# A change to a kernel

A Trainium2 kernel in raw Bass. Each change is traced through the code before it is run; then its result is given, and at the end why.

## The inputs

From the reference program:

~~~python
kernel_name = 'mk_adaln_d1_jaxref_r4_2f674a'
~~~

The reference program's inputs, by name, type and shape:

~~~text
L0_attn_inputs_q: float32 [4, 2048, 256]
L0_attn_Wq: float32 [256, 256]
L0_attn_bq: float32 [256]
L0_attn_Wk: float32 [256, 256]
L0_attn_bk: float32 [256]
L0_attn_Wv: float32 [256, 256]
L0_attn_bv: float32 [256]
L0_attn_Wo: float32 [256, 256]
L0_attn_bo: float32 [256]
L0_ffn_wqkv: float32 [2, 256, 1536]
L0_ffn_q_scale: float32 [2, 64]
L0_ffn_k_scale: float32 [2, 64]
L0_ffn_wo: float32 [2, 512, 256]
L0_ffn_ln_g: float32 [2, 256]
L0_ffn_ln_b: float32 [2, 256]
L0_ffn_w1: float32 [2, 256, 1364]
L0_ffn_b1: float32 [2, 1364]
L0_ffn_w2: float32 [2, 682, 256]
L0_ffn_b2: float32 [2, 256]
L0_c: float32 [4, 256]
L0_wmod: float32 [256, 1536]
~~~

## The kernel

This version passes the check below. Parts that the changes do not touch are left out, as marked.

~~~python
from contextlib import ExitStack, contextmanager
import concourse.bass as bass
from concourse import mybir
ALU = mybir.AluOpType
ACT = mybir.ActivationFunctionType
AXX = mybir.AxisListType.X
F32 = mybir.dt.float32
F32R = mybir.dt.float32r
BF16 = mybir.dt.bfloat16
P = 128
B, S, D = 4, 2048, 256
DC = D // P
# ... lines 13 to 18 left out
H, DH = 8, 64
# ... lines 20 to 43 left out
def setup_program(nc, ctx, dram, keep):
    with ExitStack() as own:
# ... lines 46 to 62 left out
        def _(sp):
            sp.dma_start(c_in[:, :, :], dram["c"]).then_inc(loaded, 16)
            sp.dma_start(wmod[:, :, :], dram["wmod"].rearrange("(c p) n -> p c n", p=P)).then_inc(loaded, 16)
            sp.dma_start(keep["acol"][:, :], dram["acol"]).then_inc(loaded, 16)
            sp.wait_ge(loaded, 48)
# ... lines 68 to 105 left out
        def _(dve):
# ... lines 107 to 116 left out
            for j in (1, 4):
                v = modv[:, j * DC:(j + 1) * DC, :]
                chained(nc.vector.tensor_scalar(v, v, 1.0, None, ALU.add))
            dve.wait_ge(mod_ready, 2)
            chained(nc.vector.tensor_copy(keep["garow"][:, :, :], row_ps[:, :, :]))
            for v, sg in ((keep["garow"][:, :, :], row_sign[:, :, :]), (modv[:, 5 * DC:6 * DC, :], sign[:, :, :])):
                chained(nc.vector.tensor_scalar(sg, v, 0.0, 2.0, ALU.is_ge, ALU.mult))
                chained(nc.vector.tensor_scalar(sg, sg, -1.0, None, ALU.add))
                chained(nc.vector.tensor_tensor(v, v, sg, ALU.mult))
                chained(nc.vector.tensor_scalar(v, v, 0.25, None, ALU.max))
                chained(nc.vector.tensor_tensor(v, v, sg, ALU.mult))
            for g in range(NG):
                chained(nc.vector.tensor_copy(keep["gbg"][:, g, :], modv[:, 5 * DC:6 * DC, g // GPB]))
def linear_attention_program(nc, dram, keep):
    WPB = GPB * TPG
    HPC = P // AD
    with ExitStack() as own:
# ... lines 134 to 188 left out
        names = ("idled w_in wog_set gabo_set ones_set mod1_set mod2_set stat_done mv_done ln_done rstd_done xn_done tx_done hT_done kv_done "
                 "q_done k_set vo_done ek_done ek_cut kf_done eq_done rq_done qT_done acc_done ks_set kvd_done xr_done nd_done den_cut "
                 "rcp_done o_done to_done oT_done y_done x1_done stat2_done mv2_done ln2_done rstd2_done hn_done th_done h0_done").split()
# ... lines 192 to 201 left out
        def _(sp):
            def load_x(b, g):
                sp.dma_start(xt[:, g, :, :], dram["x"][bass.ds(b, 1), g * G:(g + 1) * G, :].rearrange("a (t p) d -> p (a t) d", p=P)).then_inc(x_in[g], 16)
            def store_h0(b, g):
                sp.wait_ge(s["h0_done"], (b * GPB + g + 1) * TPG + SEED)
                sp.dma_start(dram["h0"][bass.ds(b * GPB + g, 1)].rearrange("a p n -> (a p) n"), h0[:, g % 2, :, :].rearrange("p c n -> p (c n)")).then_inc(h0_stored[g % 2], 16)
            def body(b, first, second, more):
                for g in range(GPB):
                    if second:
                        sp.wait_ge(s["x1_done"], ((b - 1) * GPB + g + 1) * TPG)
                        sp.dma_start(dram["x1"][bass.ds(b - 1, 1), g * G:(g + 1) * G, :].rearrange("a (t p) d -> p (a t) d", p=P), xr[:, g, :, :]).then_inc(x1_stored[g], 16)
                        if g > 0:
                            store_h0(b - 1, g - 1)
                    if first and more:
                        sp.wait_ge(s["xn_done"], (b * GPB + g + 1) * TPG)
                        if not second or g > 0:
                            h = g if not second else g - 1
                            sp.wait_ge(s["xr_done"], b * GPB + h + 1)
                            load_x(b + 1, h)
                if second:
                    store_h0(b - 1, GPB - 1)
                    if first and more:
                        sp.wait_ge(s["xr_done"], (b + 1) * GPB)
                        load_x(b + 1, GPB - 1)
            load_x(0, 0)
            for dst, src in ((wq, "Wq"), (wo, "Wo")):
                sp.dma_start(dst[:, :, :], dram[src].rearrange("(c p) n -> p c n", p=P)).then_inc(s["w_in"], 16)
            for j, src in enumerate(("Wk", "Wv")):
                sp.dma_start(wkv[:, :, j * D:(j + 1) * D], dram[src].rearrange("(c p) n -> p c n", p=P)).then_inc(s["w_in"], 16)
            row = lambda src: dram[src].rearrange("(a n) -> a n", a=1).to_broadcast([P, D])
            for j, src in enumerate(("bk", "bv")):
                sp.dma_start(bkv[:, j * D:(j + 1) * D], row(src)).then_inc(s["w_in"], 16)
            sp.dma_start(bo[:, :], row("bo")).then_inc(s["w_in"], 16)
            for g in range(1, GPB):
                load_x(0, g)
            bodies(sp, body)
            for g in range(GPB):
                sp.wait_ge(x1_stored[g], B * 16)
            for r in range(2):
                sp.wait_ge(h0_stored[r], B * GPB // 2 * 16 + SEED)
        @block.gpsimd
        def _(pool):
# ... lines 244 to 247 left out
            nc.gpsimd.tensor_tensor(gabo[:, :, :], garow[:, :, :], bo[:, :].unsqueeze(1).to_broadcast([P, B, D]), ALU.mult).then_inc(s["gabo_set"], 1)
            for b in range(B):
                nc.gpsimd.tensor_tensor(wog[:, b, :, :], wo[:, :, :], garow[:, b, :].unsqueeze(1).to_broadcast([P, DC, D]), ALU.mult).then_inc(s["wog_set"], 1)
            pool.wait_ge(s["gabo_set"], 1)
            def body(b, first, second, more):
                if not first:
                    return
                for g in range(GPB):
# ... lines 256 to 260 left out
                    nc.gpsimd.tensor_tensor(idle2[:, :], idle2[:, :], idle2[:, :], ALU.add).then_inc(s["idled"], 1)
                    nc.gpsimd.tensor_tensor(xr[:, g, :, :], xt[:, g, :, :], gabo[:, bass.ds(b, 1), :].to_broadcast([P, TPG, D]), ALU.add).then_inc(s["xr_done"], 1)
            bodies(pool, body)
        @block.scalar
        def _(act):
            def deviation(done, out_ln, ln_done, out, rstd_done, var, n, count):
                act.wait_ge(done, count)
# ... lines 268 to 279 left out
            def body(b, first, second, more):
                if first:
                    act.wait_ge(s["mod1_set"], b + 1)
                    modulate(b * WPB, 0)
                for w in range(WPB):
# ... lines 285 to 291 left out
                    if first:
# ... lines 293 to 297 left out
                        for fn, dst, done in ((ACT.Exp, eq, "eq_done"), (ACT.Relu, rq, "rq_done")):
                            for c in range(DC):
                                a = nc.scalar.activation(dst[:, w % 2, c, :], qp[:, c, :], fn, bias=acol[:, c:c + 1])
                            a.then_inc(s[done], 1)
                        if t == 2 and (g + 1 < GPB or more):
# ... lines 303 to 324 left out
        def _(pe):
            def turn(dst, src, done):
                for c in range(DC):
                    mm = nc.tensor.transpose(dst[:, c, :], src[:, c * P:(c + 1) * P], ident[:, :])
                mm.then_inc(s[done], 1)
# ... lines 330 to 345 left out
            def body(b, first, second, more):
                if first:
# ... lines 348 to 351 left out
                for w in range(WPB):
                    m, m2 = b * WPB + w, (b - 1) * WPB + w
                    if first:
# ... lines 355 to 365 left out
                    if first:
# ... lines 367 to 383 left out
                    if first:
# ... lines 385 to 401 left out
        def _(dve):
            def statistics(b, g, t):
# ... lines 404 to 408 left out
                nc.vector.tensor_scalar(idle[:, :], idle[:, :], 1.0, None, ALU.mult)
                nc.vector.bn_aggr(mv[:, g % 2, t, :], stats[:, t, :]).then_inc(s["mv_done"], 1)
            def normalise(b, g, t):
# ... lines 412 to 414 left out
                nc.vector.tensor_scalar(xn[:, g % 2, t, :], xt[:, g % GPB, t, :], mv[:, g % 2, t, 0:1], rstd[:, g % 2, t:t + 1],
                                        ALU.subtract, ALU.mult).then_inc(s["xn_done"], 1)
            def normalise2(b, w):
# ... lines 418 to 420 left out
                nc.vector.tensor_scalar(hn[:, g % 2, t, :], xr[:, g, t, :], mv2[:, g % 2, t, 0:1], rstd2[:, g % 2, t:t + 1],
                                        ALU.subtract, ALU.mult).then_inc(s["hn_done"], 1)
            def divide(m, w):
# ... lines 424 to 426 left out
                nc.vector.reciprocal(den[:, :, :], den[:, :, :]).then_inc(s["rcp_done"], 1)
                dve.wait_ge(s["rcp_done"], m + 1)
                nc.vector.tensor_tensor(o[:, w % 2, :].rearrange("p (c h d) -> p c h d", c=DC, d=AD), nd[:, :, 0:P].rearrange("p c (h d) -> p c h d", d=AD),
                                        den[:, :, :].unsqueeze(3).to_broadcast([P, DC, HPC, AD]), ALU.mult).then_inc(s["o_done"], 1)
            def body(b, first, second, more):
                if first:
                    if not isinstance(b, int) or b > 0:
                        dve.wait_ge(s["hT_done"], b * WPB)
                    nc.vector.tensor_scalar(mod1[:, :], modv[:, :, bass.ds(b, 1)].rearrange("p m a -> p (m a)"), 1.0, None, ALU.mult).then_inc(s["mod1_set"], 1)
                if second:
                    dve.wait_ge(s["h0_done"], (b - 1) * WPB + SEED)
                    nc.vector.tensor_scalar(mod2[:, :], modv[:, :, bass.ds(b - 1, 1)].rearrange("p m a -> p (m a)"), 1.0, None, ALU.mult).then_inc(s["mod2_set"], 1)
                    divide((b - 1) * WPB, 0)
                for w in range(WPB):
                    g, t = w // TPG, w % TPG
                    m, m2 = b * WPB + w, (b - 1) * WPB + w
                    if first:
                        dve.wait_ge(s["kv_done"], m + 1)
                        nc.vector.tensor_tensor(kk[:, w % 2, :], kvp[:, 0:D], bkv[:, 0:D], ALU.add).then_inc(s["k_set"], 1)
                        nc.vector.tensor_tensor(vo[:, w % 2, :, 0:P], kvp[:, D:].rearrange("p (c d) -> p c d", c=DC),
                                                bkv[:, D:].rearrange("p (c d) -> p c d", c=DC), ALU.add).then_inc(s["vo_done"], 1)
                    if second and g > 0:
                        normalise2(b, w - TPG)
                    if first:
# ... lines 451 to 453 left out
                        nc.vector.scalar_tensor_tensor(out=kf[:, w % 2, :], in0=kk[:, w % 2, :], scalar=0.0, in1=ek[:, w % 2, :],
                                                       op0=ALU.max, op1=ALU.add).then_inc(s["kf_done"], 1)
                    if second and w + 1 < WPB:
                        divide(m2 + 1, w + 1)
                    if first:
                        dve.wait_ge(s["rq_done"], m + 1)
                        nc.vector.scalar_tensor_tensor(out=qT[:, w, :, :], in0=eq[:, w % 2, :, :], scalar=1.0, in1=rq[:, w % 2, :, :],
                                                       op0=ALU.min, op1=ALU.add).then_inc(s["qT_done"], 1)
                        if g + 1 < GPB or more:
# ... lines 463 to 468 left out
                    if second:
# ... lines 470 to 472 left out
                        nc.vector.tensor_tensor(xr[:, g, t, :], xr[:, g, t, :], y[:, :], ALU.add).then_inc(s["x1_done"], 1)
# ... lines 474 to 476 left out
                        nc.vector.tensor_scalar(idle[:, :], idle[:, :], 1.0, None, ALU.mult)
# ... lines 478 to 481 left out
                if first:
                    dve.wait_ge(s["acc_done"], (b + 1) * WPB)
                    nc.vector.tensor_copy(ksum[:, :], acc[:, :, P]).then_inc(s["ks_set"], 1)
                    nc.vector.tensor_tensor(kvd[:, :, 0:P], acc[:, :, 0:P], blocks[:, :].unsqueeze(1).to_broadcast([P, DC, P]), ALU.mult).then_inc(s["kvd_done"], 1)
                    dve.wait_ge(s["ks_set"], b + 1)
                    for c in range(DC):
                        nc.vector.tensor_scalar(kvd[:, c, P:], blocks[:, 0:P:AD], ksum[:, c:c + 1], None, ALU.mult).then_inc(s["kvd_done"], 1)
# ... lines 489 to 506 left out
def weights_program(nc, layer, dram, keep, weights):
    with ExitStack() as own:
# ... lines 509 to 526 left out
        def _(sp):
            sp.dma_start(col[:, :], dram["cols"][layer]).then_inc(small_in, 16)
            sp.dma_start(weights["qks"][:, :, :], dram["qks"][layer:layer + 1].to_broadcast([P, 4, DH])).then_inc(small_in, 16)
            for c in range(DC):
                sp.dma_start(wqkv[:, c, :], dram["wqkv"][layer][c * P:(c + 1) * P, :]).then_inc(wqkv_in[c], 16)
            sp.dma_start(weights["wo"][:, :, :], dram["wo"][layer].rearrange("(c p) n -> p c n", p=P)).then_inc(small_in, 16)
            sp.wait_ge(small_in, 48)
# ... lines 534 to 550 left out
        def _(pool):
# ... lines 552 to 558 left out
            for c in range(DC):
                nc.gpsimd.tensor_scalar(w1s[:, c], w1[:, c], col[:, LG + c:LG + c + 1], None, ALU.mult).then_inc(scaled, 1)
# ... lines 561 to 571 left out
        def _(dve):
            for n, (w, hi, lo) in enumerate(parts):
                if n == len(parts) - 1:
                    dve.wait_ge(shift_done, 1)
                    nc.vector.tensor_tensor(col[:, B1:B1 + NUP], col[:, B1:B1 + NUP], shift[:, :], ALU.add).then_inc(shifted, 1)
# ... lines 577 to 580 left out
def layer_program(nc, layer, dram, keep, weights):
# ... lines 582 to 584 left out
    UNITS = TPG * ST
    PROJ = 3 * UNITS
    PASSES = ((0, 0), (0, 1), (1, 0))
    with ExitStack() as own:
# ... lines 589 to 602 left out
        v = sb("v", [P, ST, TPG, INNER])
        attn = sb("attn", [P, ST, PAIRS, G])
        qk = sb("qk", [P, 2, 2, H, DH])
        sq = sb("sq", [P, 2 * INNER])
        ss = sb("ss", [P, 2, 2 * H])
        lss = sb("lss", [P, 2 * H])
        rg = sb("rg", [P, 2 * H])
        nt = sb("nt", [P, 2 * H])
        rr = sb("rr", [P, 2, 2 * H])
        q8 = sb("q8", [P, 2, H])
        rot = sb("rot", [P, 2, 2, H, DH])
        qz = sb("qz", [P, 2, H, P])
        mx = sb("mx", [P, 4])
        nb = sb("nb", [P, 2, 4])
        rs = sb("rs", [P, 2, 4])
        ri = sb("ri", [P, 2, 4])
        pr = sb("pr", [P, 2, 4, 2 * P])
        prT = sb("prT", [P, 2, 4 * 2, P])
        rsw = sb("rsw", [P, G])
        act_g = sb("act_g", [P, 2, G])
        hid = sb("hid", [P, 2, 2, G], F32R)
        hn = sb("hn", [P, 2, DC, G], F32R)
        seed = sb("seed", [P, 1 + ST])
        x1 = pr[:, :, :, :].rearrange("p s a n -> p s (a n)").rearrange("p s (t d) -> p s t d", t=TPG)
        rows = prT[:, :, :, :].rearrange("p s a n -> p s (a n)").rearrange("p s (t d) -> p s t d", t=TPG)
        pj = ps("pj", [P, 2, G])
        sc = ps("sc", [P, 2, G])
        pt = ps("pt", [P, 2, G])
        tp = ps("tp", [P, G])
# ... lines 632 to 638 stand in the diff
        x_in = [sem(f"x_in{st}") for st in range(ST)]
        x1_in = [sem(f"x1_in{st}") for st in range(ST)]
        x_halo = [sem(f"x_halo{st}") for st in range(ST)]
        stored = [sem(f"stored{st}") for st in range(ST)]
        SEED = 1
        SEEDED = [s["y_used"]] + stored
        block = own.enter_context(nc.Block())
        ZEROED = 9
        @block.sync
        def _(sp):
            def load_x(i, st):
                sp.dma_start(xin[:, st, :, 1:], source[bass.ds(i + st * STEPS, 1)].rearrange("a p (c n) -> (a p) c n", c=DC)).then_inc(x_in[st], 16)
            def load_tab(i):
# ... lines 652 to 658 stand in the diff
                if last_layer:
                    sp.wait_ge(s["pt_done"], (i + 1) * UNITS * 2)
                    for st in range(ST):
                        sp.dma_start(x1[:, st, :, :], x1_rows[bass.ds(i + st * STEPS, 1)].rearrange("a (t p) d -> p (a t) d", p=P)).then_inc(x1_in[st], 16)
                if more:
                    sp.wait_ge(x_halo[1], i + 1)
                    load_x(i + 1, 1)
            sp.wait_ge(s["zeroed"], ZEROED)
            load_x(0, 0)
            load_tab(0)
            load_x(0, 1)
            with sp.Fori(0, STEPS - 1) as i:
                step(i, True)
            step(STEPS - 1, False)
        @block.gpsimd
        def _(pool):
            z = s["zeroed"]
            nc.gpsimd.memset(xin[:, :, :, 0:1], 0.0).then_inc(z, 1)
            nc.gpsimd.memset(qz[:, :, :, :], 0.0).then_inc(z, 1)
            nc.gpsimd.memset(x2[:, :, :, 0:1], 0.0).then_inc(z, 1)
            nc.gpsimd.memset(kT[:, :, :, TPG - 1, :], 0.0).then_inc(z, 1)
            nc.gpsimd.memset(v[:, :, TPG - 1, :], 0.0).then_inc(z, 1)
            nc.gpsimd.memset(band[:, :, :], 0.0).then_inc(z, 1)
            nc.gpsimd.memset(band0[:, 1:, :, :], 0.0).then_inc(z, 1)
            nc.gpsimd.memset(band0[:, 0, 0, :], 0.0).then_inc(z, 1)
            nc.gpsimd.memset(band0[:, 0, 1, :], BLOCKED).then_inc(z, 1)
            for n, seeded in enumerate(SEEDED):
                nc.gpsimd.memset(seed[:, n:n + 1], 0.0).then_inc(seeded, SEED)
            pool.wait_ge(z, ZEROED)
            for view, pattern, cm in ((band[:, 0, :], [[1, P]], -1), (band[:, 1, :], [[-1, P]], 1),
                                      (band0[:, :, 0, :], [[0, GPB], [-1, P]], 1),
                                      (band0[:, 1:, 1, :], [[0, GPB - 1], [1, P]], -1)):
                nc.gpsimd.affine_select(out=view, in_=view, compare_op=ALU.is_ge, fill=BLOCKED, base=0,
                                        pattern=pattern, channel_multiplier=cm).then_inc(s["bands"], 1)
            def scale_tab(i):
                pool.wait_ge(s["tab_in"], i * 16 + 16)
                nc.gpsimd.tensor_tensor(tab[:, :, :, :], tab[:, :, :, :], qks[:, :, :].unsqueeze(1).to_broadcast([P, TPG, 4, DH]), ALU.mult).then_inc(s["tab_set"], 1)
            def low_x(i, k):
                u, r, st, w = i * UNITS + k, k % 2, k % ST, k // ST
                pool.wait_ge(s["xh_set"], (u + 1) * DC)
# ... lines 699 to 712 stand in the diff
            def norm_p(i, k, h):
                u = i * UNITS + k
                pool.wait_ge(s["rcp_done"], u * 2 + h + 1)
                w = pr[:, h, :, :]
                nc.gpsimd.tensor_tensor(w, w, ri[:, h, :].unsqueeze(2).to_broadcast([P, 4, 2 * P]), ALU.mult).then_inc(s["pn_done"], 1)
            def ahead(i):
# ... lines 719 to 738 stand in the diff
                    ahead(i + 1)
            ahead(0)
            with pool.Fori(0, STEPS - 1) as i:
                step(i, True)
            step(STEPS - 1, False)
        @block.scalar
        def _(act):
            def high_x(i, k):
                u, r, st, w = i * UNITS + k, k % 2, k % ST, k // ST
                if w == 0:
                    act.wait_ge(x_in[st], i * 16 + 16)
                for c in range(DC):
                    o = 1 + w * P - c
                    nc.scalar.activation(xw[:, r, 0, c, :], xin[:, st, c, o:o + P], ACT.Copy).then_inc(s["xh_set"], 1)
            def take(i, k, j):
                u, r, st, w = i * UNITS + k, k % 2, k % ST, k // ST
                act.wait_ge(s["proj_done"], u * 3 + j + 1)
                dst = qk[:, r, j, :, :].rearrange("p h d -> p (h d)") if j < 2 else v[:, st, w, :]
                nc.scalar.activation(dst, pj[:, (3 * k + j) % 2, :], ACT.Copy).then_inc(s["qkv_set"], 1)
            def squares(i, k, first=False):
                u, r = i * UNITS + k, k % 2
                act.wait_ge(s["qkv_set"], u * 3 + 2)
                if not first:
                    act.wait_ge(s["sums_done"], u)
                nc.scalar.activation(sq[:, :], qk[:, r].rearrange("p j h d -> p (j h d)"), ACT.Square).then_inc(s["sq_done"], 1)
            def inverse_norms(i, k):
                u, r = i * UNITS + k, k % 2
                act.wait_ge(s["ss_done"], u + 1)
                nc.scalar.activation(lss[:, :], ss[:, r, :], ACT.Ln, scale=float(2 ** 20)).then_inc(s["ln_done"], 1)
                act.wait_ge(s["ln_done"], u + 1)
                nc.scalar.activation(rg[:, :], lss[:, :], ACT.Exp, scale=-0.5, bias=keep["ln2x10"][:, 0:1]).then_inc(s["rr_done"], 1)
            def softmax(i, k, h):
# ... lines 771 to 773 left out
                for d in range(4):
                    if d % 2 == 0:
                        act.wait_ge(s["nb_done"], (u * 2 + h) * 2 + d // 2 + 1)
# ... lines 777 to 779 left out
                    if d % 2 == 1:
                        e.then_inc(s["exp_done"], 1)
# ... lines 782 to 813 left out
                if c < FULL:
                    out, gate, bias = act_g[:, c % 2, :], HIDDEN_BANKS[c % 3][1], col[:, B1 + FULL + c:B1 + FULL + c + 1]
                else:
                    tail = slice(GATE, GATE + TAIL)
                    out, gate, bias = act_g[0:TAIL, c % 2, :], HIDDEN_BANKS[c % 3][0][tail, :], col[tail, B1 + 2 * FULL:B1 + NUP]
                nc.scalar.activation(out, gate, ACT.Gelu, bias=bias).then_inc(s["gelu_done"], 1)
            def high_hidden(i, st, c):
                m = (i * ST + st) * HC + c
                act.wait_ge(s["prod_done"], m + 1)
                if st > 0 or c >= 2:
                    act.wait_ge(s["w2_done"], m - 1)
                n = P if c < FULL else TAIL
                nc.scalar.activation(hid[0:n, c % 2, 0, :], act_g[0:n, c % 2, :], ACT.Copy).then_inc(s["hh_done"], 1)
            def step(i, more):
                for k in range(UNITS):
                    if k + 2 < UNITS:
                        act.wait_ge(s["proj_done"], (i * UNITS + k + 1) * 3)
                        high_x(i, k + 2)
                    if k > 0:
                        take_pt(i, k - 1, 1)
                    softmax(i, k, 0)
                    if k + 1 < UNITS:
                        take(i, k + 1, 2)
                        inverse_norms(i, k + 1)
                    if k > 0:
                        take_o(i, k - 1)
                    if k + 1 < UNITS:
                        take_pt(i, k, 0)
# ... lines 842 to 848 stand in the diff
                take_pt(i, UNITS - 1, 1)
                take_o(i, UNITS - 1)
                square_centred(i, 0)
                if more:
                    high_x(i + 1, 0)
# ... lines 854 to 860 stand in the diff
                square_centred(i, 1)
                if more:
                    take(i + 1, 0, 2)
                    high_x(i + 1, 1)
                inverse_deviation(i, 1)
                if more:
                    inverse_norms(i + 1, 0)
                for st in range(ST):
                    for c in range(HC):
                        if c > 0:
                            high_hidden(i, st, c - 1)
                        gelu(i, st, c)
                        if st == 0 and c == HC - 1:
                            high_norm(i, 1)
                        if st == 0 and c == 2 and more:
                            take(i + 1, 1, 0)
                            take(i + 1, 1, 1)
                            squares(i + 1, 1)
                    high_hidden(i, st, HC - 1)
                    if st == 1 and more:
                        nc.scalar.preload_act_table_set("natural_log_exp_and_others")
                    if not last_layer:
                        act.wait_ge(s["y_used"], i * ST + st + 1 + SEED)
                        act.dma_start(dram["mid"][bass.ds(i + st * STEPS, 1)].rearrange("a p (c n) -> (a p) c n", c=DC), x2[:, st, :, 1:]).then_inc(stored[st], 16)
                if last_layer:
                    for st in range(ST):
                        n = i * ST + st
                        act.wait_ge(s["rows_set"], n + 1)
# ... lines 889 to 892 left out
            take(0, 0, 0)
            take(0, 0, 1)
            squares(0, 0, first=True)
            take(0, 0, 2)
            high_x(0, 1)
            take(0, 1, 0)
            take(0, 1, 1)
            inverse_norms(0, 0)
            squares(0, 1)
            with act.Fori(0, STEPS - 1) as i:
                step(i, True)
            step(STEPS - 1, False)
            for st in range(ST):
                act.wait_ge(stored[st], STEPS * 16 + SEED)
        @block.tensor
        def _(pe):
            def project(i, k, js, bank_free=True):
                u, r = i * UNITS + k, k % 2
                pe.wait_ge(s["xl_set"], (u + 1) * DC)
                for j in js:
                    if bank_free:
                        pe.wait_ge(s["qkv_set"], u * 3 + j - 1)
                    n = 0
                    for c in range(DC):
                        for a, b in PASSES:
                            mm = nc.tensor.matmul(pj[:, (3 * k + j) % 2, :], xw[:, r, a, c, :], wqkv[:, b, c, j * INNER:(j + 1) * INNER],
                                                  start=(n == 0), stop=(n == DC * 3 - 1))
                            n += 1
# ... lines 921 to 927 stand in the diff
            def turn_k(i, k):
                u = i * UNITS + k
                pe.wait_ge(s["kn_done"], u + 1)
                pe.wait_ge(s["turn_set"], u * 3 + 2)
                turn(1)
            def turn(j):
                for c in range(PAIRS):
                    mm = nc.tensor.transpose(tp[:, c * P:(c + 1) * P], rot[:, 0, j, 2 * c:2 * c + 2, :].rearrange("p h d -> p (h d)"), ident[:, :])
                mm.then_inc(s["turn_done"], 1)
            def scores(i, k, h):
                u, r, st, w = i * UNITS + k, k % 2, k % ST, k // ST
                if h == 0:
                    pe.wait_ge(s["turn_set"], u * 3 + 3)
                for b in range(2):
                    if k > 0 or h > 0:
                        pe.wait_ge(s["exp_done"], (u * 2 + h) * 2 + b - 1)
                    if w > 0:
                        mask = band[:, :, :].unsqueeze(1).to_broadcast([P, 2, 2, P])
                    else:
                        mask = band0[:, bass.ds(i % GPB, 1), :, :].to_broadcast([P, 2, 2, P])
                    nc.tensor.matmul(sc[:, b, :].rearrange("p (a b q) -> p a b q", a=2, b=2), identb[:, :], mask, start=True, stop=False)
                    for d in range(2):
                        hd = 4 * h + 2 * b + d
                        keys = kT[:, st, hd // 2, w - 1:w + 1, :] if w > 0 else kT[:, st, hd // 2, 0:TPG:TPG - 1, :]
                        mm = nc.tensor.matmul(sc[:, b, d * 2 * P:(d + 1) * 2 * P], qz[:, r, hd, :], keys, start=False, stop=(d == 1))
                    mm.then_inc(s["s_done"], 1)
            def turn_p(i, k, h):
                u = i * UNITS + k
                pe.wait_ge(s["pn_done"], u * 2 + h + 1)
# ... lines 957 to 1017 left out
            def step(i, more):
# ... lines 1019 to 1044 left out
                pe.wait_ge(s["turn_set"], (i + 1) * UNITS * 3)
# ... lines 1046 to 1051 left out
                if more:
                    project(i + 1, 0, (0, 1), bank_free=False)
                mean(i, 1)
                if more:
# ... lines 1056 to 1063 left out
                if more:
# ... lines 1065 to 1075 left out
                    if c == 0:
                        down(i, 0, HC - 1)
                    if c == 2:
                        pe.wait_ge(s["y_used"], i * ST + 1 + SEED)
                    if c >= 2 and c < HC - 1:
                        down(i, 1, c - 2)
                if more:
                    pe.wait_ge(s["prod_done"], (i + 1) * ST * HC - 2)
                    turn_q(i + 1, 0)
                down(i, 1, HC - 3)
                down(i, 1, HC - 2)
                if more:
                    turn_k(i + 1, 0)
                if last_layer:
                    pe.wait_ge(s["prod_done"], (i + 1) * ST * HC - 1)
                    finish(i, 0)
                down(i, 1, HC - 1)
                if last_layer:
                    finish(i, 1)
                    pe.wait_ge(s["rows_set"], i * ST + 1)
            pe.wait_ge(s["zeroed"], ZEROED)
            pe.wait_ge(s["bands"], 4)
            project(0, 0, (0, 1), bank_free=False)
            project(0, 0, (2,))
            project(0, 1, (0, 1))
            turn_q(0, 0, first=True)
            turn_k(0, 0)
            with pe.Fori(0, STEPS - 1) as i:
                step(i, True)
# ... lines 1105 to 1111 stand in the diff
                dve.wait_ge(s["qkv_set"], u * 3 + j + 1)
                if not first:
                    dve.wait_ge(s["turn_done"], u * 2 + j - 1)
                nc.vector.tensor_tensor(rot[:, 0, j, :, :], qk[:, r, j], tab[:, w, j, :].unsqueeze(1).to_broadcast([P, H, DH]), ALU.mult)
                hw = DH // 2
# ... lines 1117 to 1123 stand in the diff
                nc.vector.tensor_reduce(ss[:, r, :], sq[:, :].rearrange("p (h d) -> p h d", d=DH), AXX, ALU.add).then_inc(s["sums_done"], 1)
                dve.wait_ge(s["sums_done"], u + 1)
# ... lines 1126 to 1137 stand in the diff
                u, r = i * UNITS + k, k % 2
                dve.wait_ge(s["turn_done"], u * 2 + 1)
                for e in range(2):
                    half = slice(e * DH, (e + 1) * DH)
                    nc.vector.tensor_copy(qz[half, r, e::2, :], tp[half, :].rearrange("p (a q) -> p a q", q=P)).then_inc(s["turn_set"], 1)
            def take_k(i, k):
                u, st, w = i * UNITS + k, k % ST, k // ST
                dve.wait_ge(s["turn_done"], u * 2 + 2)
                nc.vector.tensor_copy(kT[:, st, :, w, :], tp[:, :].rearrange("p (a q) -> p a q", q=P)).then_inc(s["turn_set"], 1)
            def maxima(i, k, h):
                u, r = i * UNITS + k, k % 2
                dve.wait_ge(s["q8_done"], u + 1)
                for b in range(2):
                    n = (u * 2 + h) * 2 + b + 1
                    heads = slice(2 * b, 2 * b + 2)
                    dve.wait_ge(s["s_done"], n)
                    nc.vector.tensor_reduce(mx[:, heads], sc[:, b, :].rearrange("p (d j) -> p d j", j=2 * P), AXX, ALU.max).then_inc(s["mx_done"], 1)
                    dve.wait_ge(s["mx_done"], n)
                    nc.vector.scalar_tensor_tensor(out=nb[:, h, heads], in0=mx[:, heads], scalar=-1.0, in1=q8[:, r, 4 * h + 2 * b:4 * h + 2 * b + 2],
                                                   op0=ALU.mult, op1=ALU.mult).then_inc(s["nb_done"], 1)
            def inverse_sums(i, k, h):
                u = i * UNITS + k
                dve.wait_ge(s["exp_done"], (u * 2 + h + 1) * 2)
                nc.vector.reciprocal(ri[:, h, :], rs[:, h, :]).then_inc(s["rcp_done"], 1)
            def take_pt(i, k, h):
                u = i * UNITS + k
                dve.wait_ge(s["pt_done"], u * 2 + h + 1)
                if last_layer and k == 0:
                    dve.wait_ge(stored[h], i * 16 + SEED)
                nc.vector.tensor_copy(prT[:, h, 4:8, :].rearrange("p a q -> p (a q)"), pt[:, 1, :]).then_inc(s["ptB"], 1)
            def residual(i, st):
# ... lines 1169 to 1172 left out
                nc.vector.tensor_tensor(x2[:, st, :, 1:], xin[:, st, :, 1:], (pj, sc)[st][:, :, :], ALU.add).then_inc(s["x2_done"], 1)
                dve.wait_ge(s["x2_done"], n + 1)
                nc.vector.tensor_tensor(attn[:, st, 2, :], x2[:, st, 0, 1:], x2[:, st, 1, 0:G], ALU.add).then_inc(s["xs_done"], 1)
                nc.vector.tensor_scalar(xin[:, st, 1, 0:1], xin[:, st, 1, G:G + 1], flags[:, bass.ds((i + 1) % GPB, 1)], None, ALU.mult).then_inc(x_halo[st], 1)
            def centre(i, st):
# ... lines 1178 to 1183 left out
                nc.vector.tensor_scalar(x2[:, st, 1, 0:1], x2[:, st, 1, G:G + 1], flags[:, bass.ds((i + 1) % GPB, 1)], None, ALU.mult).then_inc(s["x2_halo"], 1)
            def add_squares(i, st):
                n = i * ST + st
                dve.wait_ge(s["sqm_done"], n + 1)
                nc.vector.tensor_tensor(attn[:, st, 2, :], attn[:, st, 2, :], attn[:, st, 3, :], ALU.add).then_inc(s["sqs_done"], 1)
            def normalise(i, st):
                n = i * ST + st
                dve.wait_ge(s["rsw_done"], n + 1)
                nc.vector.tensor_tensor(attn[:, st, 0:2, :], attn[:, st, 0:2, :], rsw[:, :].unsqueeze(1).to_broadcast([P, DC, G]), ALU.mult).then_inc(s["hn_done"], 1)
# ... lines 1193 to 1195 left out
                    dve.wait_ge(s["nh_done"], n * DC + c + 1)
                    nc.vector.tensor_tensor(hn[:, 1, c, :], attn[:, st, c, :], hn[:, 0, c, :].bitcast(F32), ALU.subtract).then_inc(s["nl_done"], 1)
            def hidden(i, st, c):
                dve.wait_ge(s["gelu_done"], (i * ST + st) * HC + c + 1)
                n, at = (P, B1 + c) if c < FULL else (TAIL, B1 + 2 * FULL)
                nc.vector.scalar_tensor_tensor(out=act_g[0:n, c % 2, :], in0=HIDDEN_BANKS[c % 3][0][0:n, :], scalar=col[0:n, at:at + 1],
                                               in1=act_g[0:n, c % 2, :], op0=ALU.add, op1=ALU.mult).then_inc(s["prod_done"], 1)
            def low_hidden(i, st, c):
                dve.wait_ge(s["hh_done"], (i * ST + st) * HC + c + 1)
                n = P if c < FULL else TAIL
                nc.vector.tensor_tensor(hid[0:n, c % 2, 1, :], act_g[0:n, c % 2, :], hid[0:n, c % 2, 0, :].bitcast(F32), ALU.subtract).then_inc(s["hl_done"], 1)
            def output(i, st):
                n = i * ST + st
                dve.wait_ge(s["w2_done"], (n + 1) * HC)
                dve.wait_ge(s["x2_halo"], n + 1)
                for c in range(DC):
                    m = nc.vector.scalar_tensor_tensor(out=x2[:, st, c, 1:], in0=pj[:, c, :], scalar=col[:, B2 + c:B2 + c + 1],
                                                       in1=x2[:, st, c, 1:], op0=ALU.add, op1=ALU.add)
                m.then_inc(s["y_used"], 1)
                if last_layer:
                    dve.wait_ge(s["y_used"], n + 1 + SEED)
                    for c in range(DC):
                        m = nc.vector.tensor_scalar(x2[:, st, c, 1:], x2[:, st, c, 1:], gbg[:, bass.ds(i + st * STEPS, 1), c], None, ALU.mult)
                    m.then_inc(s["x3_done"], 1)
            def add_x1(i, st):
                n = i * ST + st
                dve.wait_ge(s["fin_done"], n + 1)
                dve.wait_ge(x1_in[st], i * 16 + 16)
                nc.vector.tensor_tensor(rows[:, st, :, :], (sc, pt)[st][:, :, :].rearrange("p j n -> p (j n)").rearrange("p (t d) -> p t d", d=D), x1[:, st, :, :], ALU.add).then_inc(s["rows_set"], 1)
# ... lines 1225 to 1246 stand in the diff
                add_squares(i, 0)
                normalise(i, 0)
                residual(i, 1)
                low_norm(i, 0)
                centre(i, 1)
                if more:
                    sums(i + 1, 0)
                add_squares(i, 1)
                normalise(i, 1)
                if more:
                    scale_q(i + 1, 0)
                for st in range(ST):
                    for c in range(HC):
                        if c > 0:
                            low_hidden(i, st, c - 1)
                        hidden(i, st, c)
# ... lines 1263 to 1295 stand in the diff
PHASE_A = ("c", "wmod", "acol", "Wq", "Wk", "Wv", "Wo", "bk", "bv", "bo", "x")
def persistent(nc, ctx):
    sb = lambda name, shape, dt=F32: ctx.enter_context(nc.sbuf_tensor(name, shape, dt))
    return {
        "gbg": sb("gbg", [P, NG, DC]),
        "ident": sb("ident", [P, P]),
        "identb": sb("identb", [P, P], BF16),
        "flags": sb("flags", [P, GPB]),
        "eps": sb("eps", [P, 1]),
        "mean_w": sb("mean_w", [P, P]),
        "ln2x10": sb("ln2x10", [P, 1]),
    }
def first_block(nc, ctx):
    sb = lambda name, shape, dt=F32: ctx.enter_context(nc.sbuf_tensor(name, shape, dt))
    return {
        "modv": sb("modv", [P, MODS * DC, B]),
        "garow": sb("garow", [P, B, D]),
        "acol": sb("acol", [P, DC]),
        "blocks": sb("blocks", [P, P]),
    }
def layout(inputs):
    import numpy as np
    a = {k.replace("L0_attn_", "").replace("L0_", ""): np.ascontiguousarray(v) for k, v in inputs.items()}
    cols = lambda v: v.reshape(-1, P).T
    out = {n: a[n] for n in ("Wq", "Wk", "Wv", "Wo", "bk", "bv", "bo", "wmod")}
    out["x"] = a["inputs_q"]
    out["c"] = np.ascontiguousarray(a["c"].reshape(B, DC, P).transpose(2, 1, 0))
    out["acol"] = np.ascontiguousarray(cols(a["bq"]))
    L = {k.replace("L0_ffn_", ""): np.ascontiguousarray(v) for k, v in inputs.items() if k.startswith("L0_ffn_")}
# ... lines 1325 to 1352 left out
def build_program(nc, arrays, out):
# ... lines 1354 to 1358 left out
    with ExitStack() as ctx:
        keep = persistent(nc, ctx)
        with ExitStack() as first:
            known = {**keep, **first_block(nc, first)}
# ... lines 1363 to 1380 left out
~~~

## The check

Each version is built for the chip and then run in the instruction-level simulator with its race detector on. The run must end, and the outputs must be finite and agree with the reference within bounds. A version can fail by a data race, a semaphore race, a deadlock, NaN or inf, wrong values, a read of memory that it has not written, or a refusal by the build. The simulator fills memory that was never written with NaN and refuses most reads of bytes that still belong to an earlier tile.

## Change 1, to the kernel above

~~~diff
--- before.py
+++ after.py
@@ -632,7 +632,7 @@
         ov = ps("ov", [P, G])
         HIDDEN_BANKS = [(tp[:, :], ov[:, :]), (sc[:, 0, :], sc[:, 1, :]), (pt[:, 0, :], pt[:, 1, :])]
         names = ("tab_in zeroed bands tab_set xh_set xl_set proj_done qkv_set sq_done sums_done ss_done ln_done rr_done newton "
-                 "rn_done q8_done rot_done sum_done kn_done turn_done turn_set s_done mx_done nb_done exp_done rcp_done pn_done "
+                 "rn_done q8_done rotq_done rotk_done sumq_done sumk_done kn_done turn_done turn_set s_done mx_done nb_done exp_done rcp_done pn_done "
                  "pt_done ptA ptB pv_done o_set wo_done x2_done x2_halo mean_done xs_done xc_done sqm_done sqs_done var_done lnw_done rsw_done "
                  "hn_done nh_done nl_done ag_done gelu_done prod_done hh_done hl_done w2_done y_used x3_done fin_done rows_set").split()
         s = {name: sem(name) for name in names}
@@ -652,7 +652,7 @@
                 sp.dma_start(tab[:, :, :, :], dram["tab"][:, bass.ds((i % GPB) * TPG, TPG), :, :]).then_inc(s["tab_in"], 16)
             def step(i, more):
                 if more:
-                    sp.wait_ge(s["rot_done"], (i + 1) * UNITS * 2)
+                    sp.wait_ge(s["rotk_done"], (i + 1) * UNITS)
                     load_tab(i + 1)
                     sp.wait_ge(x_halo[0], i + 1)
                     load_x(i + 1, 0)
@@ -699,14 +699,24 @@
                 for c in range(DC):
                     o = 1 + w * P - c
                     nc.gpsimd.tensor_tensor(xw[:, r, 1, c, :], xin[:, st, c, o:o + P], xw[:, r, 0, c, :].bitcast(F32), ALU.subtract).then_inc(s["xl_set"], 1)
-            def rotate(i, k, j):
+            def rotate_q(i, k):
                 u = i * UNITS + k
-                pool.wait_ge(s["rot_done"], u * 2 + j + 1)
-                a, b = rot[:, 0, j, :, :], rot[:, 1, j, :, :]
-                nc.gpsimd.tensor_tensor(a, a, b, ALU.add).then_inc(s["sum_done"], 1)
+                pool.wait_ge(s["rotq_done"], u + 1)
+                a, b = rot[:, 0, 0, :, :], rot[:, 1, 0, :, :]
+                nc.gpsimd.tensor_tensor(a, a, b, ALU.add).then_inc(s["sumq_done"], 1)
+            def refine_norms(i, k):
+                u, r = i * UNITS + k, k % 2
+                pool.wait_ge(s["rr_done"], u + 1)
+                nc.gpsimd.tensor_tensor(nt[:, :], rg[:, :], rg[:, :], ALU.mult).then_inc(s["newton"], 1)
+                pool.wait_ge(s["newton"], u * 3 + 1)
+                nc.gpsimd.tensor_tensor(nt[:, :], nt[:, :], ss[:, r, :], ALU.mult).then_inc(s["newton"], 1)
+                pool.wait_ge(s["newton"], u * 3 + 2)
+                nc.gpsimd.tensor_scalar(nt[:, :], nt[:, :], -0.5, 1.5, ALU.mult, ALU.add).then_inc(s["newton"], 1)
+                pool.wait_ge(s["newton"], u * 3 + 3)
+                nc.gpsimd.tensor_tensor(rr[:, r, :], nt[:, :], rg[:, :], ALU.mult).then_inc(s["rn_done"], 1)
             def norm_k(i, k):
                 u, r = i * UNITS + k, k % 2
-                pool.wait_ge(s["sum_done"], u * 2 + 2)
+                pool.wait_ge(s["sumk_done"], u + 1)
                 pool.wait_ge(s["rn_done"], u + 1)
                 kk = rot[:, 0, 1, :, :]
                 nc.gpsimd.tensor_tensor(kk, kk, rr[:, r, H:].unsqueeze(2).to_broadcast([P, H, DH]), ALU.mult).then_inc(s["kn_done"], 1)
@@ -719,20 +729,22 @@
                 low_x(i, 0)
                 scale_tab(i)
                 low_x(i, 1)
-                rotate(i, 0, 0)
-                rotate(i, 0, 1)
+                rotate_q(i, 0)
+                refine_norms(i, 0)
                 norm_k(i, 0)
             def step(i, more):
                 for k in range(UNITS):
                     if k > 0:
                         norm_p(i, k - 1, 1)
-                    if k + 1 < UNITS:
-                        rotate(i, k + 1, 0)
+                    if k == 0:
+                        rotate_q(i, 1)
                     if k + 2 < UNITS:
                         low_x(i, k + 2)
+                    if 0 < k < UNITS - 1:
+                        rotate_q(i, k + 1)
                     norm_p(i, k, 0)
                     if k + 1 < UNITS:
-                        rotate(i, k + 1, 1)
+                        refine_norms(i, k + 1)
                         norm_k(i, k + 1)
                 norm_p(i, UNITS - 1, 1)
                 if more:
@@ -842,7 +854,7 @@
                     softmax(i, k, 1)
                     if k + 2 < UNITS:
                         for j in range(2):
-                            act.wait_ge(s["rot_done"], (i * UNITS + k + 1) * 2)
+                            act.wait_ge(s["rotk_done"], i * UNITS + k + 1)
                             take(i, k + 2, j)
                         squares(i, k + 2)
                 take_pt(i, UNITS - 1, 0)
@@ -854,7 +866,7 @@
                 inverse_deviation(i, 0)
                 high_norm(i, 0)
                 if more:
-                    act.wait_ge(s["rot_done"], (i + 1) * UNITS * 2)
+                    act.wait_ge(s["rotk_done"], (i + 1) * UNITS)
                     take(i + 1, 0, 0)
                     take(i + 1, 0, 1)
                     squares(i + 1, 0)
@@ -921,7 +933,7 @@
                     mm.then_inc(s["proj_done"], 1)
             def turn_q(i, k, first=False):
                 u = i * UNITS + k
-                pe.wait_ge(s["sum_done"], u * 2 + 1)
+                pe.wait_ge(s["sumq_done"], u + 1)
                 if not first:
                     pe.wait_ge(s["turn_set"], u * 3)
                 turn(0)
@@ -1105,7 +1117,7 @@
             step(STEPS - 1, False)
         @block.vector
         def _(dve):
-            def rotate(i, k, j, first=False):
+            def rotate(i, k, j, done, first=False):
                 u, r, w = i * UNITS + k, k % 2, k // ST
                 if k == 0 and j == 0:
                     dve.wait_ge(s["tab_set"], i + 1)
@@ -1117,7 +1129,14 @@
                 for e in range(2):
                     m = nc.vector.tensor_tensor(rot[:, 1, j, :, e * hw:(e + 1) * hw], qk[:, r, j, :, (1 - e) * hw:(2 - e) * hw],
                                                 tab[:, w, 2 + j, e * hw:(e + 1) * hw].unsqueeze(1).to_broadcast([P, H, hw]), ALU.mult)
-                m.then_inc(s["rot_done"], 1)
+                m.then_inc(done, 1)
+            def rotate_q(i, k, first=False):
+                rotate(i, k, 0, s["rotq_done"], first)
+            def rotate_k(i, k, first=False):
+                rotate(i, k, 1, s["rotk_done"], first)
+                dve.wait_ge(s["rotk_done"], i * UNITS + k + 1)
+                a, b = rot[:, 0, 1, :, :], rot[:, 1, 1, :, :]
+                nc.vector.tensor_tensor(a, a, b, ALU.add).then_inc(s["sumk_done"], 1)
             def sums(i, k):
                 u, r = i * UNITS + k, k % 2
                 dve.wait_ge(s["sq_done"], u + 1)
@@ -1126,12 +1145,6 @@
                 nc.vector.tensor_scalar(ss[:, r, :], ss[:, r, :], 1e-24, None, ALU.max).then_inc(s["ss_done"], 1)
             def scale_q(i, k):
                 u, r = i * UNITS + k, k % 2
-                dve.wait_ge(s["rr_done"], u + 1)
-                nc.vector.tensor_tensor(nt[:, :], rg[:, :], rg[:, :], ALU.mult).then_inc(s["newton"], 1)
-                dve.wait_ge(s["newton"], u * 2 + 1)
-                nc.vector.scalar_tensor_tensor(out=nt[:, :], in0=nt[:, :], scalar=-0.5, in1=ss[:, r, :], op0=ALU.mult, op1=ALU.mult).then_inc(s["newton"], 1)
-                dve.wait_ge(s["newton"], u * 2 + 2)
-                nc.vector.scalar_tensor_tensor(out=rr[:, r, :], in0=nt[:, :], scalar=1.5, in1=rg[:, :], op0=ALU.add, op1=ALU.mult).then_inc(s["rn_done"], 1)
                 dve.wait_ge(s["rn_done"], u + 1)
                 nc.vector.tensor_scalar(q8[:, r, :], rr[:, r, 0:H], QK_SCALE, None, ALU.mult).then_inc(s["q8_done"], 1)
             def take_q(i, k):
@@ -1225,22 +1238,22 @@
             def step(i, more):
                 for k in range(UNITS):
                     if 0 < k < UNITS - 1:
-                        rotate(i, k + 1, 0)
+                        rotate_q(i, k + 1)
                     maxima(i, k, 0)
                     if k > 0:
                         take_pt(i, k - 1, 1)
                     if 0 < k < UNITS - 1:
-                        rotate(i, k + 1, 1)
+                        rotate_k(i, k + 1)
                     inverse_sums(i, k, 0)
                     if k + 1 < UNITS:
                         sums(i, k + 1)
                         take_q(i, k + 1)
-                        scale_q(i, k + 1)
                     maxima(i, k, 1)
                     take_pt(i, k, 0)
                     inverse_sums(i, k, 1)
                     if k + 1 < UNITS:
                         take_k(i, k + 1)
+                        scale_q(i, k + 1)
                 residual(i, 0)
                 take_pt(i, UNITS - 1, 1)
                 centre(i, 0)
@@ -1263,33 +1276,33 @@
                         if st == 0 and c == HC - 1:
                             low_norm(i, 1)
                         if st == 0 and c == 4 and more:
-                            rotate(i + 1, 0, 0)
-                            rotate(i + 1, 0, 1)
+                            rotate_q(i + 1, 0)
+                            rotate_k(i + 1, 0)
                         if st == 1 and c == HC - 1 and more:
                             take_q(i + 1, 0)
                     low_hidden(i, st, HC - 1)
                     if st == 1 and more:
                         take_k(i + 1, 0)
                     if st == 1 and not last_layer and more:
-                        rotate(i + 1, 1, 0)
-                        rotate(i + 1, 1, 1)
+                        rotate_q(i + 1, 1)
+                        rotate_k(i + 1, 1)
                     if st == 1 and last_layer:
                         add_x1(i, 0)
                     output(i, st)
                 if last_layer:
                     if more:
-                        rotate(i + 1, 1, 0)
-                        rotate(i + 1, 1, 1)
+                        rotate_q(i + 1, 1)
+                        rotate_k(i + 1, 1)
                     add_x1(i, 1)
             dve.wait_ge(s["zeroed"], ZEROED)
-            rotate(0, 0, 0, first=True)
-            rotate(0, 0, 1, first=True)
+            rotate_q(0, 0, first=True)
+            rotate_k(0, 0, first=True)
             sums(0, 0)
             scale_q(0, 0)
             take_q(0, 0)
             take_k(0, 0)
-            rotate(0, 1, 0)
-            rotate(0, 1, 1)
+            rotate_q(0, 1)
+            rotate_k(0, 1)
             with dve.Fori(0, STEPS - 1) as i:
                 step(i, True)
             step(STEPS - 1, False)
~~~

### Trace

1. The diff, hunk by hunk.
 - Names: `rot_done` becomes `rotq_done`/`rotk_done`; `sum_done` becomes `sumq_done`/`sumk_done`.
 - SP: the wait before `load_tab(i + 1)` becomes `rotk_done >= (i + 1) * UNITS`.
 - Pool helpers: `rotate` becomes `rotate_q` (rot index 0 only); the new `refine_norms` works on `nt`, `rg`, `ss`, `rr`, `newton`, `rn_done`; `norm_k` waits on `sumk_done`.
 - Pool order: `ahead` ends with `rotate_q, refine_norms, norm_k`; in `step`, `low_x(k+2)` comes before `rotate_q(k+1)` for k > 0, and `refine_norms(k+1)` precedes `norm_k(k+1)`.
 - ACT: two waits move to `rotk_done`.
 - PE: `turn_q` waits on `sumq_done`.
 - DVE helpers: `rotate` takes a `done`; `rotate_k` gains the add into `rot[:, 0, 1]`; `scale_q` loses its Newton step and keeps the `rn_done` wait and the q8 write.
 - DVE order: `scale_q(k+1)` moves after `take_k(k+1)`; call sites are renamed.

2. Arithmetic of the Newton step. Before: `(rg*rg * -0.5 * ss + 1.5) * rg`. After: `nt = rg*rg`, `nt = nt*ss`, `nt = -0.5*nt + 1.5`, `rr = nt*rg`. The value is the same up to rounding. All operands are SBUF fp32, so Pool's lack of a PSUM port does not matter. `newton` gets three increments per unit before the `rn_done` instruction, and the waits are `u*3+1`, `+2`, `+3`: u=0 gives 1, 2, 3 and u=8 gives 25, 26, 27. Each dependent Pool instruction waits on its producer, which meets the Trainium skill's warning that program order alone does not synchronise the Q7 cores. Closed.

3. Can ACT overwrite `rg` while Pool still reads it? `inverse_norms(u)` waits `ss_done >= u+1`. `sums(u)` on DVE comes after `scale_q(u-1)`, which waits `rn_done >= u`; the Pool instruction behind that count is the last reader of `rg` for u-1. Closed by `dve.wait_ge(s["rn_done"], u + 1)`. The same wait protects `ss[:, r]` against `sums(u)`.

4. Can Pool overwrite `rr[:, r]` while DVE reads it for unit u-2? `refine_norms(u)` waits `rr_done`, hence `ss_done(u)`, and DVE issues `sums(u)` only after `maxima(u-2)` has waited `q8_done >= u-1`. That read has completed. `norm_k(u-2)` on Pool also reads `rr`, and its `kn_done` leads to `turn_k` and `take_k(u-2)`, which DVE waits for before `sums(u)`. Closed.

5. The rot buffers. `rotate_k` waits `rotk_done >= u+1` before adding, then raises `sumk_done`; `norm_k` waits for it on Pool. The next `rotate_k(u+1)` waits `turn_done >= 2(u+1)`, which covers `turn_k(u)`. `rotate_q(u+1)` waits `turn_done >= 2u+1`, which covers `turn_q(u)`, itself after the Pool add. For `qk`, `take(k+2, j)` waits on `rotk_done` of unit k; `rotate_q` of that unit is earlier on DVE, whose queue is strict FIFO by the Trainium skill's TensorE page. Closed, and the tab reload closes by the same argument.

6. Waits inside the k loop. UNITS is `TPG * ST`; ST is 2 and TPG is set on a line left out. The last index is called L = UNITS - 1.
 - Prologue: DVE issues `rotate_q(0,0)`, `rotate_k(0,0)`, `sums(0,0)`, then `scale_q(0,0)`. Pool's `ahead(0)` finds `rotq_done = 1`, passes `rotate_q`, and `refine_norms(0,0)` raises `rn_done` to 1. Passes.
 - k=0: Pool does `rotate_q(0,1)`, whose DVE half was issued in the prologue, then `norm_p(0,0)` after `inverse_sums(0,0)`, then `refine_norms(0,1)` after `sums(0,1)`. DVE reaches `scale_q(0,1)` last. Passes.
 - Middle trip: `low_x(k+2)` precedes Pool's `rotate_q(k+1)`. It needs ACT's `high_x(k+2)`, which waits for the projections of unit k, not for `turn_q(k+1)`. DVE issues its `rotate_q(k+1)` first in the trip, and `sums(k+1)` before `take_k`. No printed line makes a cycle.
 - k=L: neither engine rotates; Pool ends with `norm_p(i, L, 1)`.

7. The step boundary, i=0 with `more` true. Does `scale_q(i + 1, 0)` still stand where its input can arrive? After the k loop DVE issues `residual(i,0)` and so on, `sums(i + 1, 0)`, `add_squares(i, 1)`, `normalise(i, 1)`, and then
   `if more: scale_q(i + 1, 0)`
 before `for st in range(ST)`. That call was left in place. With u = UNITS it now waits `rn_done >= UNITS + 1`. So far `refine_norms` has run for units 0..L, so `rn_done = UNITS`.

8. Who raises `rn_done` to UNITS + 1? Only Pool, in `ahead(1)`, whose order is `low_x(i, 0)`, `scale_tab(i)`, `low_x(i, 1)`, `rotate_q(i, 0)`, `refine_norms(i, 0)`, `norm_k(i, 0)`. Pool's `rotate_q(1, 0)` executes `pool.wait_ge(s["rotq_done"], u + 1)`, that is UNITS + 1.
 DVE has raised `rotq_done` for units 0 and 1 in the prologue and for units 2..L at k = 1..L-1: UNITS in all. The next increment is `rotate_q(i + 1, 0)` under `if st == 0 and c == 4 and more`, inside the hidden loop, after `scale_q(i + 1, 0)`.
 Does anything else raise either semaphore? `rotq_done` is passed only in DVE's `rotate_q`, and `rn_done` appears only in `refine_norms`. No seed touches them, since `SEEDED` holds `y_used` and `stored`.

9. The cycle follows. DVE sits at `rn_done >= UNITS+1`; Pool sits in front of `refine_norms(1, 0)` at `rotq_done >= UNITS+1`; the increment lies behind DVE's own wait. Before the change `scale_q` did the Newton step on DVE from `rr_done`, which ACT raises without Pool, so its early place was harmless. Neither queue can pass its blocked wait, whatever the timing.

10. Remaining places. On ACT, `inverse_norms(i + 1, 0)` can raise `rr_done`, but Pool is not yet at that wait. `turn_q(1, 0)` on PE would wait for `sumq_done` as well. The two extra semaphores are small growth. No race in the printed lines is met earlier.

11. Weighing: steps 2 to 6 close. Steps 7 to 9 give a circular wait at the first step boundary, certain on every schedule. The forecast is a hang before any final output, with DVE and Pool waiting on each other.

Verdict before the run: it deadlocks (chance of passing: 2 in 100).

### Result

The version deadlocked.

~~~text
DeadlockException: Deadlock detected!
simulate(): machine quiescent with 9 timeline(s) still parked — deadlock:
  Core 0: DVE waits for PL, PL waits for DVE.
  The program has branches, so an instruction said to be still to come may never run.
  Core 0: DVE is stuck at I-9496 (TensorScalarPtr, kernel.py:1149): l0_rn_done (Sem114) is 8 and must be >= 9. PL I-4955 (TensorTensor, kernel.py:716) adds 1 on each pass of its loop, and PL is stuck in that loop at I-5209; 14 more instructions would add to it.
  Core 0: PL is stuck at I-5209 (TensorTensor, kernel.py:706): l0_rotq_done (Sem116) is 8 and must be >= 9. DVE I-8925 (TensorTensor, kernel.py:1130) adds 1 on each pass of its loop, and DVE is stuck in that loop at I-9496; 13 more instructions would add to it.
  Core 0: ACT is stuck at I-5973 (Activation, kernel.py:838): l0_prod_done (Sem150) is 0 and must be >= 1. DVE I-9502 (TensorScalarPtr, kernel.py:1214) would add 1, but comes 2 instructions after I-9496, where DVE is stuck; 23 more instructions would add to it.
  Core 0: PE is stuck at I-15819 (FusedRegOps, just before kernel.py:1021): l0_qkv_set (Sem107) is 27 and must be >= 29. ACT I-5432 (Activation, kernel.py:769) adds 1 on each pass of its loop, and ACT is stuck in that loop at I-5973; 42 mor
~~~

## Trying a fix

Steps 7 to 9 found this fault: DVE's boundary `scale_q(i + 1, 0)` holds `rn_done` at 8 of 9, while Pool's `rotate_q(1, 0)` holds `rotq_done` at 8 of 9. With the Pool order in `ahead` left as it is, the call must follow DVE's rotation; after `take_k(i + 1, 0)`, `turn_done` and `kn_done` already imply `rn_done`. The message is cut.

~~~diff
--- before.py
+++ after.py
@@ -1267,6 +1267,4 @@
                 add_squares(i, 1)
                 normalise(i, 1)
-                if more:
-                    scale_q(i + 1, 0)
                 for st in range(ST):
                     for c in range(HC):
@@ -1284,4 +1282,5 @@
                     if st == 1 and more:
                         take_k(i + 1, 0)
+                        scale_q(i + 1, 0)
                     if st == 1 and not last_layer and more:
                         rotate_q(i + 1, 1)
~~~

DVE now issues `rotate_q(i + 1, 0)` at `c == 4` before it waits on `rn_done`. The later place adds no dependency beyond `take_k`, and still precedes `maxima(i + 1, 0, 0)` and `sums(i + 1, 1)`, so `q8`, `rg` and `ss` stay guarded. All semaphore totals and memory sizes stay the same. The remaining risk is a race or stall in the later steps that the deadlock hid, or in left-out lines; the printed order shows none, so a pass is likely. Chance of passing: 90 in 100.

The patched version passed the check.

The pass confirms that the cycle at the step boundary is gone, in the simulator only; the patched version was not run on a chip. The two hunks move one call, so this cures the fault without adding order beyond what `take_k(i + 1, 0)` already needs. Given up is the early write of `q8` before the hidden loop. Directly after `rotate_k(i + 1, 0)` at `c == 4` is another place the code offers, not run.

## Why change 1 failed

The rule comes from the code and the message: each queue waits in order for an increment that stands behind the other's wait. Before the change, `scale_q` did the Newton step on DVE from `rr_done`. That count needs Pool's `low_x(i + 1, 0)`, through `xl_set` and the projections, but it needs no rotation on Pool, so the early place was safe. A chip would hang too; the Trainium skill's debugging page names unsatisfiable semaphore waits as a cause of hangs.

The trace in hindsight. Steps 7 to 9 decided it: the `scale_q` call left in place, the Pool order in `ahead`, and the count UNITS against UNITS + 1. Two of their phrases are too wide. Step 8 says that `rn_done` appears only in `refine_norms`; it is raised only there, but `norm_k` and `scale_q` wait on it. Step 9 says that ACT raises `rr_done` without Pool; the projections behind it need Pool's `low_x`, which stands ahead of the rotation in `ahead`. Neither changes the cycle. Step 10's point that ACT can raise `rr_done` agrees with ACT being stuck later, at `prod_done`. Step 6's claim of no cycle in the middle trip leaned on PE step lines that are left out; the first run got past the k loop of step 0, and the patched version ran to the end, which settles that doubt in the simulator. The race closings in steps 3 to 5 are supported by the same pass.

To carry over. When part of a computation moves to another engine and its old call becomes a wait on that engine, check at every call site, the loop-boundary prefetch included, that neither the new producer nor the instructions ahead of it on its engine need, directly or through a third engine, anything issued after that wait.
